# A change to a kernel

A Trainium2 kernel in raw Bass. Each change is traced through the code before it is run; then its result is given, and at the end why.

## The inputs

The reference program's inputs, by name, type and shape:

~~~text
x: float32 [8, 128, 256]
ctx_2048: float32 [8, 128, 256]
mask_Bx1x2048_fk1: float32 [8, 1, 256]
mask_BxS2_bk0: bool [8, 128]
L0_xattn_Wq: float32 [128, 128]
L0_xattn_bq: float32 [128]
L0_xattn_Wk: float32 [128, 128]
L0_xattn_bk: float32 [128]
L0_xattn_Wv: float32 [128, 128]
L0_xattn_bv: float32 [128]
L0_ffn_gate_w: float32 [256, 8]
L0_ffn_gate_b: float32 [8]
L0_ffn_w1: float32 [8, 256, 1024]
L0_ffn_b1: float32 [8, 1024]
L0_ffn_w2: float32 [8, 1024, 256]
L0_ffn_b2: float32 [8, 256]
L1_xattn_context_lens: int32 [1]
L1_xattn_Wq: float32 [256, 256]
L1_xattn_bq: float32 [256]
L1_xattn_gq: float32 [256]
L1_xattn_Wk: float32 [256, 256]
L1_xattn_bk: float32 [256]
L1_xattn_gk: float32 [256]
L1_xattn_Wv: float32 [256, 256]
L1_xattn_bv: float32 [256]
L1_xattn_Wk_img: float32 [256, 256]
L1_xattn_bk_img: float32 [256]
L1_xattn_gk_img: float32 [256]
L1_xattn_Wv_img: float32 [256, 256]
L1_xattn_bv_img: float32 [256]
L1_xattn_Wo: float32 [256, 256]
L1_xattn_bo: float32 [256]
L1_ffn_W1: float32 [1024, 256]
L1_ffn_b1: float32 [1024]
L1_ffn_W2: float32 [256, 1024]
L1_ffn_b2: float32 [256]
L1_ffn_s_act1: float32 [1]
L1_ffn_s_act2: float32 [1]
L2_xattn_Wq: float32 [256, 2048]
L2_xattn_Wk: float32 [256, 2048]
L2_xattn_Wv: float32 [256, 2048]
L2_xattn_Wo: float32 [2048, 256]
L2_ffn_W: float32 [256, 256]
L2_ffn_b: float32 [256]
L2_ffn_lora_A: float32 [8, 16, 256]
L2_ffn_lora_B: float32 [8, 256, 16]
L2_ffn_gate_w: float32 [8, 256]
L2_ffn_gate_b: float32 [8]
L3_ffn_attn_norm_w: float32 [256]
L3_ffn_q_w: float32 [2048, 256]
L3_ffn_k_w: float32 [512, 256]
L3_ffn_v_w: float32 [512, 256]
L3_ffn_o_w: float32 [256, 2048]
L3_ffn_q_norm_w: float32 [128]
L3_ffn_k_norm_w: float32 [128]
L3_ffn_ffn_norm_w: float32 [256]
L3_ffn_gate_w: float32 [8, 256]
L3_ffn_wg: float32 [8, 176, 256]
L3_ffn_wu: float32 [8, 176, 256]
L3_ffn_wd: float32 [8, 256, 176]
~~~

## The kernel

This version passes the check below. Parts that the changes do not touch are left out, as marked.

~~~python
from contextlib import ExitStack
import numpy as np
import concourse.bass as bass
from concourse import mybir
F32 = mybir.dt.float32
BF16 = mybir.dt.bfloat16
U8 = mybir.dt.uint8
U32 = mybir.dt.uint32
I32 = mybir.dt.int32
ALU = mybir.AluOpType
ACT = mybir.ActivationFunctionType
AX = mybir.AxisListType
B, T, D = 8, 128, 256
NT = B * T
KD = D // 128
# ... lines 16 to 44 left out
def build(nc, x, ctx, ctxT, mask, maskT, kvmask, a_wqT, a_wkT, a_wvT, a_bq, a_bk, a_bv, a_sel,
          b_gate, b_gateb, b_w1, b_w2, b_b2, b_upper, b_part, b_steps, c_w, c_bqk, c_gqk, c_bv, c_wo, c_bo, head16,
          d_w1, d_b1, d_w2, d_b2, d_s1, d_s2, e_wq, e_wk, e_wv, e_wo,
# ... lines 48 to 50 left out
    with ex:
# ... lines 52 to 55 left out
        P = ex.enter_context(nc.psum_tensor("P", [128, 8, 512], F32))
# ... lines 57 to 60 left out
        CT = sb("CT", [128, KD, NT + T])
# ... lines 62 to 69 left out
        big1 = sb("big1", [128, 16384])
# ... lines 71 to 120 left out
        def transposes_act(act, s):
            for b in range(B):
                act.wait_ge(tb_pe, B * (s - 1) + b + 1)
                act.activation(XNT[:, :, b * T:b * T + T],
                               P[:, b % 2, 0:256].rearrange("p (k t) -> p k t", k=KD),
                               ACT.Copy).then_inc(tb_ev, 1)
        a2, a3 = Arena(big2), Arena(big3)
        third = Arena(big1)
        third.at = 8192
        QS, KS = ([A.view([128, H, D], BF16) for A in (a2, a2, third)] for _ in range(2))
        PLACED = nc.dram_tensor("placed", (2, 8, 16, D), F32, kind="Internal").ap()
# ... lines 132 to 141 left out
        a1 = Arena(big1)
# ... lines 143 to 158 left out
        SCR = nc.dram_tensor("scr_qk", (B, 3, 2, 128, D), BF16, kind="Internal").ap()
        SCRE = nc.dram_tensor("scr_e", (B, 2, 18, D), BF16, kind="Internal").ap()
        SCR1 = nc.dram_tensor("scr_1", (3, H * D), BF16, kind="Internal").ap()
# ... lines 162 to 170 left out
        k_wts = big1[:, 12288:16384].rearrange("p (g k n) -> p g k n", g=4, k=KD)
# ... lines 172 to 174 left out
        KEYS = nc.dram_tensor("keys_t", (2, 4, 4, 128, 4 * T), F32, kind="Internal").ap()
# ... lines 176 to 191 left out
        def key_take(act, p):
# ... lines 193 to 195 left out
            act.activation(k_out[p], P[:, key_bank(p), :], ACT.Copy).then_inc(k_ev, 1)
# ... lines 197 to 200 left out
        def key_part(pe, p, lo, hi):
            g, r, j = key_place(p)
            if lo == 0:
                if p in (0, 4, 16, 24):
                    pe.wait_ge(k_w[g], 32 if g == 0 else 16)
                if p == 8:
                    pe.wait_ge(k_ct, 16)
# ... lines 208 to 213 left out
            for k in range(KD):
                t = pe.matmul(P[:, key_bank(p), lo:hi], k_wts[:, g, k, 128 * j:128 * j + 128],
                              CT[:, k, 512 * r + lo:512 * r + hi], start=(k == 0), stop=(k == KD - 1))
            if hi == 512:
                t.then_inc(k_pe, 1)
        def s0_loads(sp):
# ... lines 220 to 230 left out
            sp.dma_start(CT[:, :, 0:512], ctxT.rearrange("(k p) n -> p k n", p=128)[:, :, 0:512]).then_inc(k_w[0], 16)
# ... lines 232 to 236 left out
            sp.dma_start(CT[:, :, 512:NT], ctxT.rearrange("(k p) n -> p k n", p=128)[:, :, 512:NT]).then_inc(k_ct, 16)
        def s0_behind(sp, n):
            if n == 0:
                sp.dma_start(X[:, 4:8, :], x.rearrange("b c t -> c b t")[:, 4:8, :]).then_inc(ld_x2, 16)
# ... lines 241 to 442 left out
        def s0_dve(dve):
# ... lines 444 to 483 left out
            for step in range(STEPS + H):
# ... lines 485 to 493 left out
                if n < 2 and h in (5, 7):
                    if (n, h) == (0, 5):
                        dve.wait_ge(ld_x2, 16)
# ... lines 497 to 505 left out
        def s0_act(act):
# ... lines 507 to 514 left out
            def values(n):
# ... lines 516 to 518 left out
                act.activation(Vt.rearrange("p c d -> p (c d)"), P[:, 6, 0:256], ACT.Copy).then_inc(a_ve, 1)
# ... lines 520 to 525 left out
            act.activation(bqs, bqk[:, 0:1], ACT.Copy, scale=float(8.0 ** -0.5)).then_inc(a_tmq, 1)
# ... lines 527 to 542 left out
            def take_sums(m):
# ... lines 544 to 546 left out
                act.activation(AB.rearrange("p s t -> p (s t)"), P[:, 4, :], ACT.Copy).then_inc(a_ab, 1)
            def take_last(s):
# ... lines 549 to 551 left out
                act.activation(AB[:, s, :], P[:, 4 + s, s * D:s * D + D], ACT.Copy).then_inc(a_ab, 1)
# ... lines 553 to 586 left out
            act.activation(Ya, P[:, 7, 0:D], ACT.Copy).then_inc(a_ab, 1)
# ... lines 588 to 653 left out
        w1x = [big1[:, 2056 * u:2056 * u + 2056] for u in range(3)]
        w2x = [big1[:, 6168 + 2048 * u:8216 + 2048 * u].rearrange("p (f d) -> p f d", f=FC) for u in range(3)]
        hT = [big1[:, 12312 + 1024 * u:13336 + 1024 * u].rearrange("p (f t) -> p f t", f=FC) for u in range(2)]
        G2 = big1[:, 0:4096].rearrange("p (b w d) -> p b w d", b=B, w=2)
# ... lines 658 to 692 left out
        XD = nc.dram_tensor("moe_x", (NT, D), F32, kind="Internal").ap()
        YD = nc.dram_tensor("moe_y", (2 * NT + 128 * NB, D), F32, kind="Internal").ap()
# ... lines 695 to 756 left out
        def s1_sp(sp):
# ... lines 758 to 761 left out
                    b_w[j % 3], 16)
            sp.wait_ge(cst_p, 5)
            sp.wait_ge(b_pos, POS0 + 8)
            for j in range(NB):
                e = sp.value_load(eb[0:1, j:j + 1], min_val=0, max_val=NE - 1)
                if j >= 3:
                    sp.wait_ge(b_h, FC * (j - 2))
                weights1(j, e)
                if j == 1:
                    sp.wait_ge(b_xg[0], 16)
                if j >= 3:
                    sp.wait_ge(b_dn, B + j - 2)
                weights2(j, e)
                if j == 6:
                    sp.wait_ge(d_st, 2)
                    sp.dma_start(SCRM, d_am).then_inc(d_ld, 16)
# ... lines 778 to 783 stand in the diff
                sp.dma_start(G2[:, b], YD[0:2 * NT, :].rearrange("(w b p) d -> b p w d", w=2, p=128)[b]).then_inc(
                    b_ga[b // 2][0], 16)
        def experts(eng, body):
            with eng.Fori(0, 3) as i:
                body(i, False)
            body(3, True)
        def ranks_pe(pe, done):
            seen = sel.rearrange("p b e -> p (b e)")
            pe.matmul(P[:, 7, 0:B * NE], upper, seen, start=True, stop=False)
            for b in range(B - 1):
                pe.matmul(P[:, 7, NE * b + NE:B * NE].rearrange("p (b e) -> p b e", e=NE), ones_b,
                          sel[:, b:b + 1, :].broadcast_to([128, B - 1 - b, NE]), start=False, stop=(b == B - 2))
            for b in range(B):
                m = pe.matmul(P[:, 6, 0:NE], ones_b, sel[:, b, :], start=(b == 0), stop=(b == B - 1))
            m.then_inc(done, 1)
        def slots_pe(pe, done):
# ... lines 800 to 862 left out
        def s1_act(act):
# ... lines 864 to 868 left out
            for half in range(2):
                t = act.activation(combT[:, 512 * half:512 * half + 512], P[0:NE, 5 - half, :], ACT.Copy)
# ... lines 871 to 1014 left out
        def before(n, k=1, j=None):
# ... lines 1016 to 1038 left out
        after = Arena(big3)
        after.at = ar3.at
        d_w1f, d_w2f = ar3.view([128, KD, F0]), ar3.view([128, FC, D])
        c_ex, c_pt = ([after.view([128, 8, T]) for _ in range(2)] for _ in range(2))
        low3 = Arena(big3)
        d_w1q, d_w2q = low3.view([128, KD, F0], BF16), low3.view([128, FC, D], BF16)
        d_all = low3.view([128, 2 * 128])
        d_bt = [ar3.view([128, D]) for _ in range(3)] + [sm.view([128, D]) for _ in range(2)]
        d_b2b = d_bt[0]
        d_b1c = sm.view([128, FC])
        d_bs = [sm.view([128, FC]) for _ in range(4)]
        d_sc = sm.view([128, 16])
        d_am = sm.view([128, 2])
        SCRM = nc.dram_tensor("scr_m", (128, 2), F32, kind="Internal").ap()
        (d_ld, d_st, d_q, d_up, d_h, d_hs, d_hq_, d_dn, d_yb, d_acc) = (
            sem("d_" + n) for n in "ld st q up h hs hq dn yb acc".split())
        c_m = [sm.view([128, 8]) for _ in range(2)]
        c_sst, c_vet, c_rst = (sm.view([128, 2, 2]) for _ in range(3))
        (c_ld, c_pj, c_tr, c_s, c_t, c_pv, c_y, c_qkf, c_v, c_qkn, c_mx, c_PTv, c_rz, c_o, c_x, c_ss, c_qkT, c_exp,
         c_PT, c_cb, c_ve, c_rs, c_kbd) = (
# ... lines 1059 to 1064 stand in the diff
        LN23 = {what: i for i, what in enumerate(ORDER)}
        FED = 6
        TURNS23 = []
        TURNED = {}
        for k in range(B + 1):
            TURNS23 += [("attend", k - 1)] * (0 <= k - 1 < B) + [("feed", k - 3)] * (0 <= k - 3 < FED)
            TURNED[k] = 2 * B + len(TURNS23)
        TB23 = {what: 2 * B + i + 1 for i, what in enumerate(TURNS23)}
        FEED_BANK = [7] * FED + [6] * (B - FED)
        def s2_sp(sp):
            sp.wait_ge(xn_ready, 2 * B)
            for dst, src in ((cw, c_w.rearrange("(k p) n -> p k n", p=128)),
                             (cwo, c_wo.rearrange("(k p) n -> p k n", p=128)), (cbqk, rows(c_bqk)),
                             (cgqk, rows(c_gqk)), (cbv, rows(c_bv)), (cbo, rows(c_bo)), (hm, head16)):
                sp.dma_start(dst, src).then_inc(c_ld, 16)
            for dst, src in ((d_w1f, d_w1.rearrange("(k p) f -> p k f", p=128)),
                             (d_w2f, d_w2.rearrange("(f p) d -> p f d", p=128)), (d_b1c, d_b1), (d_b2b, rows(d_b2)),
# ... lines 1082 to 1141 left out
                signed(d_b1c, d_sc[:, 12:13], b1r, b1s, 25)
            elif j == 19:
                limit(d_b2b, d_sc[:, 11:12], b2a_, 30)
            elif j == 20:
                rounded(b2a_, b2r, b2m, 34)
            elif j == 21:
                signed(d_b2b, d_sc[:, 9:10], b2r, b2s, 39)
        QK_BANK, V_BANK = ([4 * (n == 1) + i for n in range(B)] for i in range(2))
        def s23_pe(pe):
            def project_context(n):
                if n >= 2:
                    pe.wait_ge(c_qkT, n)
                    pe.wait_ge(c_v, n)
                if n >= 4:
                    pe.wait_ge(tb_ev, TURNED[n - 3])
                for w, dst in ((1, P[:, QK_BANK[n], D:2 * D]), (2, P[:, V_BANK[n], 0:D])):
# ... lines 1158 to 1163 stand in the diff
                    t = pe.matmul(P[:, QK_BANK[n], 0:D], XNT[:, k, n * T:n * T + T], cw[:, k, 0:D], start=(k == 0),
                                  stop=(k == KD - 1))
                t.then_inc(c_pj, 1)
            def turn_routed(b):
                pe.wait_ge(xn_ready, 2 * B + b + 1)
                if b > 0:
                    pe.wait_ge(tb_ev, B + b)
                for k in range(KD):
                    t = pe.transpose(P[:, 7, k * T:k * T + T], XN[:, b, k * 128:k * 128 + 128], idf[:, :])
                t.then_inc(tb_pe, 1)
            def turn(n):
                pe.wait_ge(c_qkn, n + 1)
                for j in range(4):
                    t = pe.transpose(P[:, QK_BANK[n], j * T:j * T + T], c_qn[:, j // 2, j % 2 * 128:j % 2 * 128 + 128], idf[:, :])
                t.then_inc(c_tr, 1)
            def scores(h):
# ... lines 1180 to 1185 stand in the diff
                if h >= 2:
                    pe.wait_ge(c_PT, h - 1)
                for i in range(2):
                    half = slice(64 * i, 64 * i + 64)
                    t = pe.matmul(P[:, 2 + 2 * c + i, :], c_qT[n % 2][half, c, :], c_kb[n % 2][half, c], start=True,
                                  stop=True)
                t.then_inc(c_s, 1)
            def turn_probs(h):
                pe.wait_ge(c_exp, h + 1)
                for j in range(8):
                    t = pe.transpose(P[:, 2 + 2 * (h % 2) + j // 4, j % 4 * T:j % 4 * T + T], c_ex[h % 2][:, j, :],
                                     idf[:, :])
                t.then_inc(c_t, 1)
            def weigh(h):
                n, c = divmod(h, 2)
                pe.wait_ge(c_PT, h + 1)
# ... lines 1202 to 1236 left out
                        pe.wait_ge(c_x, B)
                    elif n > 0:
                        pe.wait_ge(d_yb, n)
                else:
                    pe.wait_ge(d_h, 2 * n + 1)
                for f in range(4):
                    for k in range(KD):
                        t = pe.matmul(P[:, FEED_BANK[n], f * T:f * T + T],
                                      d_w1q[:, k, 512 * i + 128 * f:512 * i + 128 * f + 128], d_xq[n % 2][:, k, :],
                                      start=(k == 0), stop=(k == KD - 1))
                t.then_inc(d_up, 1)
            def down(n):
                pe.wait_ge(d_hq_, 2 * n + 2)
                for f in range(FC):
                    t = pe.matmul(P[:, FEED_BANK[n], 0:D], d_hq[:, f, :], d_w2q[:, f, :], start=(f == 0), stop=(f == FC - 1))
                t.then_inc(d_dn, 1)
# ... lines 1253 to 1258 stand in the diff
                if 0 <= w + 1 < HALVES:
                    scores(w + 1)
                if 0 <= w < HALVES:
                    turn_probs(w)
                if not odd:
                    if 0 <= k - 1 < B:
                        output(k - 1)
                    if 0 <= k - 3 < B:
                        down(k - 3)
                    if 2 <= k + 2 < B:
                        project_context(k + 2)
                        project_rows(k + 2)
                    elif k == -2:
                        project_rows(0)
                else:
                    if 0 <= k - 1 < B:
                        turn_rows(k, 1)
                    if 0 <= k - 2 < B:
                        up(k - 2, 1)
                    if 0 <= k + 2 < B:
                        turn(k + 2)
                    if k == -2:
                        project_rows(1)
                if not odd and 0 <= k - 2 < B:
                    up(k - 2, 0)
                if 0 <= w < HALVES:
# ... lines 1285 to 1290 stand in the diff
                act.wait_ge(c_t, h + 1)
                if h >= 2:
                    act.wait_ge(c_pv, h - 1)
                bank = 2 + 2 * (h % 2)
                act.activation(c_pt[h % 2].rearrange("p j t -> p (j t)"),
                               P[:, bank:bank + 2, :].rearrange("p a n -> p (a n)"), ACT.Copy).then_inc(c_PT, 1)
            def exps(h):
                act.wait_ge(c_mx, h + 1)
                if h >= 2:
                    act.wait_ge(c_t, h - 1)
                for j in range(8):
                    t = act.activation(c_ex[h % 2][:, j, :], P[:, 2 + 2 * (h % 2) + j // 4, j % 4 * T:j % 4 * T + T],
                                       ACT.Exp, bias=c_m[h % 2][:, j:j + 1])
                t.then_inc(c_exp, 1)
            def squares(n):
                act.wait_ge(c_qkf, n + 1)
# ... lines 1307 to 1313 left out
            def copy_qk(n):
# ... lines 1315 to 1318 left out
                act.activation(c_qT[n % 2].rearrange("p j t -> p (j t)"), P[:, QK_BANK[n], :], ACT.Copy).then_inc(c_qkT, 1)
            def copy_rows(k, bank):
                act.wait_ge(tb_pe, TURNED[k])
                for i, (what, n) in enumerate((("attend", k - 1), ("feed", k - 3))):
                    if (what, n) in TB23:
                        act.activation(XNT[:, :, n * T:n * T + T],
                                       P[:, bank, i * D:i * D + D].rearrange("p (k t) -> p k t", k=KD),
                                       ACT.Copy).then_inc(tb_ev, 1)
            def relu(n, i):
                act.wait_ge(d_up, 2 * n + i + 1)
                if n > 0:
                    act.wait_ge(d_hq_, 2 * n - 1 + i)
                for f in range(4):
                    t = act.activation(d_hf[:, 4 * i + f, :], P[:, FEED_BANK[n], f * T:f * T + T], ACT.Relu,
                                       bias=d_b1c[:, 4 * i + f:4 * i + f + 1], scale=d_sc[:, 12:13])
                t.then_inc(d_h, 1)
            def copy_routed(b):
# ... lines 1336 to 1341 stand in the diff
                k, odd = divmod(w, 2)
                if 0 <= w < HALVES:
                    copy_probs(w)
                if 0 <= w + 1 < HALVES:
                    exps(w + 1)
                if not odd:
                    if 0 <= k - 2 < B:
                        relu(k - 2, 0)
                    if 0 <= k + 2 < B:
                        squares(k + 2)
                else:
                    if 0 <= k + 2 < B:
                        copy_qk(k + 2)
                    if 0 <= k - 1 < B:
                        copy_rows(k, 1)
                    if 0 <= k - 2 < B:
# ... lines 1358 to 1363 stand in the diff
                dve.wait_ge(c_pj, n + 1)
                if n > 0:
                    dve.wait_ge(c_ss, n)
                    dve.wait_ge(c_qkn, n)
                dve.tensor_tensor(c_qk.rearrange("p a d -> p (a d)"), P[:, QK_BANK[n], :], cbqk, ALU.add).then_inc(c_qkf, 1)
            def values(n):
                if n >= 3:
                    dve.wait_ge(c_pv, 2 * n - 4)
                for i in range(2):
                    pair = lambda v: v.rearrange("p (q i d) -> p q i d", i=2, d=16)[:, :, i, :]
                    t = dve.tensor_tensor(c_vp[n % 3].rearrange("p (q i) d -> p q i d", i=2)[:, :, i, 16 * i:16 * i + 16],
                                          pair(P[:, V_BANK[n], 0:D]), pair(cbv), ALU.add)
                t.then_inc(c_v, 1)
            def normalise(n):
                dve.wait_ge(c_rs, n + 1)
                dve.wait_ge(c_qkf, n + 1)
# ... lines 1380 to 1533 left out
        e_wqs = big1[:, 2048:6144].rearrange("p (g k n) -> p g k n", g=4, k=KD)
        e_kr = [big1[:, at:at + 2048].rearrange("p (g j t) -> p g j t", g=4, j=4) for at in (0, 6144)]
        e_wvs = big1[:, 8192:12288].rearrange("p (g k n) -> p g k n", g=4, k=KD)
        e_wos = big1[:, 12288:16384].rearrange("p (h d) -> p h d", h=H)
# ... lines 1538 to 1543 left out
        e_V = [big3[:, 3328:3840], big3[:, 6912:7424]]
        e_mx, e_bi, e_z, e_r = ([sm.view([128, 4]) for _ in range(2)] for _ in range(4))
        (e_ld, e_s, e_qk, e_v, e_t, e_pv, e_y, e_qkT, e_exp, e_PT, e_max, e_bias, e_rz, e_pn, e_vs, e_oT, e_x) = (
# ... lines 1547 to 1554 left out
        (f_ld, f_pj, f_one, f_x1, f_g, f_ex, f_c, f_t, f_T, f_y, f_x2) = (
# ... lines 1556 to 1562 left out
        (m_ld, m_pre, m_sc, m_a, m_b, m_max, m_exp, m_rz, m_rv, m_pn, m_tr, m_T, m_y, m_x) = (
            sem("m_" + n) for n in "ld pre sc a b max exp rz rv pn tr T y x".split())
        h_wks, h_wvs = (big1[:, 1024 * j:1024 * j + 1024].rearrange("p (k n) -> p k n", k=KD) for j in range(2))
        h_wqs = big1[:, 2048:6144].rearrange("p (g k n) -> p g k n", g=4, k=KD)
        h_wos = big1[:, 6144:10240].rearrange("p (h d) -> p h d", h=H)
# ... lines 1568 to 1579 left out
        h_ss, h_sv, h_sr = (sm.view([128, B]) for _ in range(3))
        h_qs, h_qv, h_rq = (sm.view([128, 4, 4]) for _ in range(3))
        h_ks, h_kv, h_rk = (sm.view([128, 4]) for _ in range(3))
        h_mx, h_bi, h_z, h_r = ([sm.view([128, 4]) for _ in range(2)] for _ in range(4))
        h_ys, h_yv, h_yr = (sm.view([128, 1]) for _ in range(3))
        NM = 4 * B
        LAST = NM - 1
        h_pq, h_pkv, h_qt, h_kt, h_s, h_t, h_pv, h_y, i_lg, i_lt, i_up, i_dn = pe_again = (
            a_qk, a_p1, a_p2, a_pv, a_v, a_mt, a_ot, c_pj, c_tr, c_s, c_t, c_pv)
        (h_tab, h_h2, h_r1, h_qrd, h_k1, h_k2, h_krd, h_vs, h_max, h_bias, h_rz, h_pn, h_oT, h_hid, h_x,
         i_LG, i_a, i_acc) = dve_again = (
            a_zero, a_one, a_max, a_m, a_x, a_mp, a_mtc, a_exs, a_free, a_rz, a_o, a_tmq, c_qkf, c_v, c_qkn,
            c_rz, c_mx, c_PTv)
        h_qss, h_kss, h_qT, h_kT, h_exp, h_PT, h_yss, i_lgT, i_sl, h_s0 = act_again = (
            a_e, c_ss, c_qkT, c_exp, c_PT, d_h, b_lgT, b_cTs, b_h, a_ab)
        h_v0, h_r0, h_qve, h_rqs, h_kve, h_rks, h_yve, h_yrs, i_cc = pool_again = (
# ... lines 1596 to 1606 stand in the diff
        h_ld3, HLD30 = a_ldv, 48
        def again(eng, sems):
            for s in sems:
                eng.sem_clear(s)
        def SQUARES_FIRST(m):
            return m < 3 or m % 4 == 1
        def row_at(G, first):
            b, rest = divmod(G - first, 4)
            return b if rest == 0 and 0 <= b < B else None
        ENDS, MEANS, TURNS = [], [], []
        for G in range(4, 2 * NM + 8):
            for what, first in (("full", 5), ("lora", 8), ("memory", 11), ("out", NM + 5)):
                if row_at(G, first) is not None:
                    ENDS.append((what, row_at(G, first)))
            for what, first in (("full", 4), ("lora", 7), ("memory", 10)):
                if row_at(G, first) is not None:
                    MEANS.append((what, row_at(G, first)))
            for what, first in (("grouped", 12), ("memory", 8), ("lora", 5)):
                if row_at(G, first) is not None:
                    TURNS.append((what, row_at(G, first)))
        XN_AT = {what: 5 * B + i + 1 for i, what in enumerate(ENDS)}
        LN_AT = {what: i for i, what in enumerate(MEANS)}
        TB_AT = {what: 4 * B + i + 1 for i, what in enumerate(TURNS)}
        def key_row(sp, b):
            if b >= 2:
# ... lines 1632 to 1647 stand in the diff
            key_row(sp, 1)
        def s57_sp(sp):
            sp.wait_ge(xn_ready, 3 * B + LN23["attend", B - 1] + 1)
# ... lines 1651 to 1656 stand in the diff
                             (h_c, h_cos), (h_sn, h_sin), (h_ca, causal)):
                sp.dma_start(dst, src).then_inc(h_lt, 16)
# ... lines 1659 to 1672 stand in the diff
        def s47_pe(pe, last_rows):
            output2, turn_rows23, up3, down3 = last_rows
            def queries4(m):
                b, g = divmod(m, 4)
                if m > 0:
                    pe.wait_ge(e_qkT, m)
                for j in range(4):
                    for k in range(KD):
                        t = pe.matmul(P[:, 0, j * T:j * T + T], e_wqs[:, g, k, j * 128:j * 128 + 128],
# ... lines 1682 to 1690 stand in the diff
                t.then_inc(e_v, 1)
            def scores4(m):
                pe.wait_ge(e_qkT, m + 1)
                b, g = divmod(m, 4)
                if g == 0:
                    pe.wait_ge(k_rd[b % 2], KRD0 + 16 * (b // 2) + 16)
                if m >= 2:
                    pe.wait_ge(e_exp, m - 1)
                for j in range(4):
                    t = pe.matmul(P[:, 3 + m % 2, j * T:j * T + T], e_q[m % 2][:, j, :], e_kr[b % 2][:, g, j, :],
                                  start=True, stop=True)
                t.then_inc(e_s, 1)
            def turn_probs4(m):
                pe.wait_ge(e_pn, m + 1)
                if m > 0:
                    pe.wait_ge(e_oT, m)
                for j in range(4):
                    t = pe.transpose(P[:, 5, j * T:j * T + T], e_p[m % 2][:, j, :], idf[:, :])
# ... lines 1709 to 1715 stand in the diff
                t.then_inc(e_pv, 1)
            def output4(m):
                b, g = divmod(m, 4)
                pe.wait_ge(e_oT, m + 1)
                if m == 0:
                    pe.wait_ge(tb_ev, TURNED[B])
                if g == 0 and b > 0:
                    pe.wait_ge(e_x, b)
                for j in range(4):
                    t = pe.matmul(P[:, 7, 0:D], e_o[:, j, :], e_wos[:, 4 * g + j, :], start=(g == 0 and j == 0),
                                  stop=(g == 3 and j == 3))
                if g == 3:
                    t.then_inc(e_y, 1)
            def turn_rows(what, b, src):
                for k in range(KD):
                    t = pe.transpose(P[:, 6, k * T:k * T + T], src[:, k * 128:k * 128 + 128], idf[:, :])
# ... lines 1732 to 1756 left out
                    pe.wait_ge(tb_ev, TB_AT["memory", b] - 1)
                    turn_rows("memory", b, XN[:, b, :])
                elif row_at(G, 10) is not None:
                    b = row_at(G, 10)
                    pe.wait_ge(m_pn, b + 1)
                    pe.wait_ge(f_one, min(b + 2, B))
                    pe.transpose(P[:, 6, 0:T], m_t, idf[:, :]).then_inc(m_tr, 1)
            def third(G):
                if row_at(G, 5) is not None:
                    b = row_at(G, 5)
                    pe.wait_ge(tb_ev, TB_AT["lora", b])
                    if b == 0:
                        pe.wait_ge(f_ld, FLD0 + 48)
                    for k in range(KD):
                        t = pe.matmul(P[:, 6, 0:NF], XNT[:, k, b * T:b * T + T], f_ws[:, k, :], start=(k == 0),
                                      stop=(k == KD - 1))
# ... lines 1773 to 1779 stand in the diff
                    pe.wait_ge(tb_ev, TB_AT["memory", b])
                    for k in range(KD):
                        t = pe.matmul(P[:, 6, 0:T], XNT[:, k, b * T:b * T + T], CT[:, k, b * T:b * T + T],
                                      start=(k == 0), stop=(k == KD - 1))
# ... lines 1784 to 1790 stand in the diff
                    pe.wait_ge(h_vs, b)
                pe.wait_ge(tb_ev, TB_AT["grouped", b])
                for k in range(KD):
                    t = pe.matmul(P[:, 1, :], XNT[:, k, b * T:b * T + T], h_wks[:, k, :], start=(k == 0),
                                  stop=(k == KD - 1))
                t.then_inc(h_pkv, 1)
            def values(b):
                pe.wait_ge(h_kT, b + 1)
                for k in range(KD):
                    t = pe.matmul(P[:, 1, :], XNT[:, k, b * T:b * T + T], h_wvs[:, k, :], start=(k == 0),
                                  stop=(k == KD - 1))
                t.then_inc(h_pkv, 1)
            def queries(m):
                b, g = divmod(m, 4)
                if m > 0:
                    pe.wait_ge(h_qss, m)
# ... lines 1807 to 1849 left out
                b, g = divmod(m, 4)
                pe.wait_ge(h_oT, m + 1)
                if m == 0:
                    pe.wait_ge(h_ld3, HLD30 + 32)
                if g == 0 and b > 0:
                    pe.wait_ge(h_hid, b)
                for j in range(4):
                    t = pe.matmul(P[:, 7, 0:D], h_o[:, j, :], h_wos[:, 4 * g + j, :], start=(g == 0 and j == 0),
                                  stop=(g == 3 and j == 3))
                if g == 3:
                    t.then_inc(h_y, 1)
            def turn_fed():
                pe.wait_ge(d_yb, B)
                pe.wait_ge(xn_ready, 5 * B)
                for i in range(B - FED):
                    for k in range(KD):
# ... lines 1866 to 1872 stand in the diff
            values4(0)
            down3(B - 3)
            scores4(0)
            up3(B - 2, 0)
            queries4(1)
            for m in range(NM):
                if m == CLEAR:
                    again(pe, pe_again)
                if m + 1 < NM:
                    scores4(m + 1)
                if m + 2 < NM:
                    queries4(m + 2)
                first(m)
                turn_probs4(m)
                if m == LAST - 1:
                    pe.wait_ge(e_qkT, NM)
# ... lines 1889 to 1891 left out
                if m == LAST:
# ... lines 1893 to 1908 left out
                    values4(m + 1)
                if m == LAST:
                    values(0)
                third(m)
                if m < 2:
                    up3(B - 2 + m, 1 - m)
                if m == 4:
                    turn_fed()
                weigh4(m)
            pe.wait_ge(e_exp, NM)
            pe.wait_ge(h_tab, 2)
            scores(0)
            turn_queries(1)
            pe.wait_ge(h_ld2, HLD20 + 32)
            queries(2)
            for m in range(NM):
# ... lines 1925 to 1931 stand in the diff
                first(NM + m)
                if m == 0:
                    pe.wait_ge(e_oT, NM)
                turn_probs(m)
                second(NM + m)
                if m == 0:
                    output4(LAST)
                if m == 1:
                    pe.wait_ge(e_x, B)
                if m > 0:
                    output(m - 1)
                if m + 2 < NM:
                    turn_queries(m + 2)
                if b + 1 < B and g == 0:
                    keys(b + 1)
                if b + 1 < B and g == 2:
# ... lines 1948 to 1952 left out
                if m - 1 in AHEAD:
                    pe.wait_ge(tb_ev, 7 * B + AHEAD[m - 1] + 1)
                    if AHEAD[m - 1] == 0:
                        pe.wait_ge(i_ld, ILD0 + 16)
# ... lines 1957 to 1972 left out
        def copy_normalised(act, b):
            act.wait_ge(tb_pe, 7 * B + b + 1)
            act.activation(XNT[:, :, b * T:b * T + T], P[:, 6, 0:D].rearrange("p (k t) -> p k t", k=KD),
                           ACT.Copy).then_inc(tb_ev, 1)
        def s47_act(act, last_rows):
            copy_rows23, relu = last_rows
            def copy_qk4(m):
# ... lines 1980 to 1982 left out
                act.activation(e_q[m % 2].rearrange("p j t -> p (j t)"), P[:, 0, :], ACT.Copy).then_inc(e_qkT, 1)
# ... lines 1984 to 1991 left out
            def copy_probs4(m):
                act.wait_ge(e_t, m + 1)
                if m > 0:
                    act.wait_ge(e_pv, m)
                act.activation(e_pt.rearrange("p j t -> p (j t)"), P[:, 5, :], ACT.Copy).then_inc(e_PT, 1)
            def copy_rows(what, b):
                act.wait_ge(tb_pe, TB_AT[what, b])
                act.activation(XNT[:, :, b * T:b * T + T], P[:, 6, 0:D].rearrange("p (k t) -> p k t", k=KD),
                               ACT.Copy).then_inc(tb_ev, 1)
# ... lines 2001 to 2020 left out
            def second(G):
                if row_at(G, 5) is not None:
                    copy_rows("lora", row_at(G, 5))
                elif row_at(G, 7) is not None:
# ... lines 2025 to 2028 left out
                    act.activation(f_xaT, P[:, 6, 0:128], ACT.Copy).then_inc(f_T, 1)
                elif row_at(G, 8) is not None:
                    copy_rows("memory", row_at(G, 8))
                elif row_at(G, 10) is not None:
# ... lines 2033 to 2036 left out
                    act.activation(m_pt, P[:, 6, 0:T], ACT.Copy).then_inc(m_T, 1)
# ... lines 2038 to 2058 left out
            def copy_keys(b):
                act.wait_ge(h_kt, b + 1)
                act.activation(h_kTs.rearrange("p j t -> p (j t)"), P[:, 1, :], ACT.Copy).then_inc(h_kT, 1)
            def copy_queries(m):
                act.wait_ge(h_qt, m + 1)
                act.activation(h_qTs.rearrange("p j t -> p (j t)"), P[:, 3, :], ACT.Copy).then_inc(h_qT, 1)
# ... lines 2065 to 2073 left out
            def copy_probs(m):
# ... lines 2075 to 2077 left out
                act.activation(h_pts.rearrange("p j t -> p (j t)"), P[:, 5, :], ACT.Copy).then_inc(h_PT, 1)
# ... lines 2079 to 2087 left out
            for m in range(NM):
# ... lines 2089 to 2097 left out
                if m == LAST - 1:
                    key_squares(0)
                    query_squares(0)
                if m == LAST:
# ... lines 2102 to 2110 left out
                if m == 4:
                    act.wait_ge(tb_pe, 4 * B)
                    for i in range(B - FED):
                        act.activation(XNT[:, :, (FED + i) * T:(FED + i) * T + T],
                                       P[:, 6, i * D:i * D + D].rearrange("p (k t) -> p k t", k=KD),
                                       ACT.Copy).then_inc(tb_ev, 1)
# ... lines 2117 to 2124 left out
                copy_probs(m)
                if m + 1 < NM:
                    exps(m + 1)
                first(NM + m)
                second(NM + m)
                if m + 2 < NM:
                    copy_queries(m + 2)
                if m + 3 < NM:
                    query_squares(m + 3)
                if b > 0 and g == 0:
                    out_squares(b - 1)
                if b + 1 < B and g == 0:
                    key_squares(b + 1)
                if b + 1 < B and g == 2:
                    copy_keys(b + 1)
            out_squares(B - 1)
# ... lines 2141 to 2147 stand in the diff
            def maxima4(m):
                dve.wait_ge(e_s, m + 1)
                dve.tensor_reduce(e_mx[m % 2], P[:, 3 + m % 2, :].rearrange("p (j t) -> p j t", j=4), AX.X, ALU.max,
                                  negate=True).then_inc(e_max, 1)
                dve.wait_ge(e_max, m + 1)
                if m >= 2:
                    dve.wait_ge(e_exp, m - 1)
                dve.tensor_scalar(e_bi[m % 2], e_mx[m % 2], SCALE, None, ALU.mult).then_inc(e_bias, 1)
            def divide4(m):
                dve.wait_ge(e_exp, m + 1)
                dve.reciprocal(e_r[m % 2], e_z[m % 2]).then_inc(e_rz, 1)
                dve.wait_ge(e_rz, m + 1)
                dve.tensor_tensor(e_p[m % 2], e_p[m % 2], e_r[m % 2].rearrange("p (j a) -> p j a", a=1)
                                  .broadcast_to([128, 4, T]), ALU.mult).then_inc(e_pn, 1)
            def copy_out4(m):
                dve.wait_ge(e_pv, m + 1)
# ... lines 2164 to 2167 left out
            def masks():
# ... lines 2169 to 2174 left out
                dve.wait_ge(f_ld, FLD0 + 48)
# ... lines 2176 to 2352 left out
            for m in range(NM):
# ... lines 2354 to 2357 left out
                if m == LAST:
                    middle(LAST - 1)
                    late(LAST - 1)
# ... lines 2361 to 2369 left out
                if m == LAST - 1:
# ... lines 2371 to 2381 left out
                if m != LAST - 1:
                    middle(m)
                if m == LAST:
                    rotate_queries(1)
                    copy_values(0)
                if m != LAST - 1:
                    late(m)
            copy_out4(LAST)
# ... lines 2390 to 2417 left out
        def s47_pool(pool):
# ... lines 2419 to 2450 left out
            for m in range(NM):
                if m == CLEAR:
                    pool.wait_ge(e_pv, m)
                    again(pool, pool_again)
                    pool.wait_ge(e_pv, m + 1)
                row_rms(m)
                if m == LAST - 1:
                    key_rms(0)
                    query_rms(0)
                if m == LAST:
# ... lines 2461 to 2475 left out
        ir1 = Arena(big1)
# ... lines 2477 to 2486 left out
        NG = len(i_xg)
        k_st, MY0 = i_w[:3] + [m_y], 16 * KP // 4
        IXS0 = [16 * len(range(u, NB, 4)) for u in range(4)] + [0] * 6
        i_rank, IRANK0 = b_lg, 0
        i_tr, ITR0 = b_lt, 1
        i_th, ITH0 = b_cT, 1
        i_pos, IPOS0 = d_hs, 2 * B
        i_y, IY0 = d_yb, B
        i_xt, IXT0 = d_acc, B
        i_hc, IHC0 = e_PT, NM
        i_add, IADD0 = b_acc, 3 * B
        i_xd, IXD0 = d_ld, 128
        def s8_sp(sp):
            def weights1(j, e):
                sp.dma_start(i_w1[j % NW].rearrange("p k n -> p (k n)"),
                             i_wgu[bass.ds(e, 1)].rearrange("a p n -> p (a n)")).then_inc(i_w[j % NW], 16)
            def weights2(j, e):
                sp.dma_start(i_w2[j % NW].rearrange("p c d -> p (c d)"),
                             i_wd[bass.ds(e, 1)].rearrange("a p n -> p (a n)")).then_inc(i_w[j % NW], 16)
            sp.dma_start(i_gs, i_gate.rearrange("(k p) e -> p k e", p=128)).then_inc(i_ld, 16)
            for b in range(B):
                sp.wait_ge(xn_ready, 8 * B + b + 1)
                sp.dma_start(XD[128 * b:128 * b + 128, :], XN[:, b, :]).then_inc(i_xd, 16)
            sp.dma_start(part, b_part).then_inc(m_ld, 16)
            sp.dma_start(steps, rows(b_steps)).then_inc(m_ld, 16)
            sp.wait_ge(cst_p, 6)
            sp.wait_ge(i_pos, IPOS0 + 8)
            for j in range(NB):
                e = sp.value_load(eb[0:1, j:j + 1], min_val=0, max_val=NE - 1)
                if j == 3:
                    sp.wait_ge(i_xs[1], IXS0[1] + 16)
                if j >= NW:
                    sp.wait_ge(i_up, j - NW + 1)
                weights1(j, e)
                if j >= NW:
                    sp.wait_ge(i_dn, j - NW + 1)
                weights2(j, e)
            sp.wait_ge(b_sc, 32 * NB)
# ... lines 2525 to 2589 left out
        def s8_act(act):
# ... lines 2591 to 2597 left out
            def copy_hidden(j):
# ... lines 2599 to 2601 left out
                act.activation(i_hT[j % 2].rearrange("p c t -> p (c t)"), P[0:IC, 2 + j % 2, 0:256],
                               ACT.Copy).then_inc(i_hc, 1)
# ... lines 2604 to 2707 left out
        def _(dve):
# ... lines 2709 to 2721 left out
            dve.memset(CT[:, :, NT:], 0.0)
# ... lines 2723 to 2734 left out
def _layout(i):
# ... lines 2736 to 2754 left out
    out = {
# ... lines 2756 to 2777 left out
        "e_wq": f["L2_xattn_Wq"], "e_wk": f["L2_xattn_Wk"], "e_wv": f["L2_xattn_Wv"], "e_wo": f["L2_xattn_Wo"],
# ... lines 2779 to 2794 left out
def kernel(**inputs):
# ... lines 2796 to 2799 left out
    args = {k: nc.dram_tensor(k, a.shape, mybir.dt.from_np(a.dtype), kind="ExternalInput").ap()
            for k, a in arrays.items()}
    args["out"] = nc.dram_tensor("out", (B, T, D), F32, kind="ExternalOutput").ap()
# ... lines 2803 to 2805 left out
~~~

## The check

Each version is built for the chip and then run in the instruction-level simulator with its race detector on. The run must end, and the outputs must be finite and agree with the reference within bounds. A version can fail by a data race, a semaphore race, a deadlock, NaN or inf, wrong values, a read of memory that it has not written, or a refusal by the build. The simulator fills memory that was never written with NaN and refuses most reads of bytes that still belong to an earlier tile.

## Change 1, to the kernel above

~~~diff
--- before.py
+++ after.py
@@ -778,6 +778,7 @@
                 if j == 7:
                     sp.wait_ge(d_ld, 112)
                     sp.dma_start(d_all, rows(SCRM.rearrange("p a -> (p a)").rearrange("(o n) -> o n", o=1))).then_inc(d_ld, 16)
+            sp.dma_start(v_w, e_wv.rearrange("(k p) n -> p k n", p=128)[:, :, 1024:1536]).then_inc(v_ld, 16)
             sp.wait_ge(b_sc, 16 * NB)
             sp.wait_ge(b_dn, B + NB)
             for b in range(B):
@@ -1059,6 +1060,7 @@
             sem("c_" + n) for n in ("ld pj tr s t pv y qkf v qkn mx PTv rz o x ss qkT exp PT cb ve rs kbd").split())
         HALVES = 2 * B
         WINDOWS = range(-4, 2 * B)
+        EARLY_AT = {-4: (4,), -3: (5,), -2: (6, 7)}
         ORDER = [("attend", 0), ("attend", 1)]
         for m in range(B):
             ORDER += [("attend", m + 2)] * (m + 2 < B) + [("feed", m)]
@@ -1158,6 +1160,15 @@
                     for k in range(KD):
                         pe.matmul(dst, CT[:, k, n * T:n * T + T], cw[:, k, w * D:w * D + D], start=(k == 0),
                                   stop=(k == KD - 1))
+            def early_values(i):
+                if i == 0:
+                    pe.wait_ge(v_ld, VLD0 + 16)
+                if i >= 2:
+                    pe.wait_ge(v_ev, i - 1)
+                for k in range(KD):
+                    t = pe.matmul(P[:, 2 + i % 2, :], CT[:, k, i * T:i * T + T], v_w[:, k, :], start=(k == 0),
+                                  stop=(k == KD - 1))
+                t.then_inc(v_pe, 1)
             def project_rows(n):
                 pe.wait_ge(tb_ev, B + n + 1)
                 for k in range(KD):
@@ -1180,6 +1191,8 @@
                 n, c = divmod(h, 2)
                 pe.wait_ge(c_qkT, n + 1)
                 pe.wait_ge(c_kbd, h + 1)
+                if h == 0:
+                    pe.wait_ge(v_ev, B)
                 if h == 1:
                     pe.wait_ge(c_qkT, 2)
                     pe.wait_ge(c_v, 2)
@@ -1253,6 +1266,8 @@
             pe.wait_ge(c_ld, CLD0 + 112)
             project_context(0)
             project_context(1)
+            for i in range(4):
+                early_values(i)
             turn_routed(0)
             for w in WINDOWS:
                 k, odd = divmod(w, 2)
@@ -1285,6 +1300,8 @@
                     weigh(w)
                 if 1 <= w + 5 < B:
                     turn_routed(w + 5)
+                for i in EARLY_AT.get(w, ()):
+                    early_values(i)
             return output, turn_rows, up, down
         def s23_act(act):
             def copy_probs(h):
@@ -1336,6 +1353,13 @@
                 act.wait_ge(tb_pe, B + b + 1)
                 act.activation(XNT[:, :, b * T:b * T + T], P[:, 7, 0:D].rearrange("p (k t) -> p k t", k=KD),
                                ACT.Copy).then_inc(tb_ev, 1)
+            def early_values(i):
+                act.wait_ge(v_pe, i + 1)
+                act.activation(v_out[i], P[:, 2 + i % 2, :], ACT.Copy).then_inc(v_ev, 1)
+                act.wait_ge(v_ev, i + 1)
+                act.dma_start(VALS[i], v_out[i]).then_inc(v_st, 16)
+            for i in range(4):
+                early_values(i)
             act.wait_ge(d_st, D_READY)
             copy_routed(0)
             for w in WINDOWS:
@@ -1358,6 +1382,8 @@
                         relu(k - 2, 1)
                 if 1 <= w + 5 < B:
                     copy_routed(w + 5)
+                for i in EARLY_AT.get(w, ()):
+                    early_values(i)
             return copy_rows, relu
         def s23_dve(dve):
             def bias(n):
@@ -1596,11 +1622,23 @@
             a_qkf, a_vp, a_p, a_parts, a_cc, c_cb, c_ve, c_rs, a_rt)
         h_ld, h_ld2, h_lt, i_ld, i_z = map(sem, ("h_ld", "h_ld2", "h_lt", "i_ld", "i_z"))
         CLEAR = 6
-        ld_x2, FLD0 = f_ld, 16
+        ld_x2, FLD0 = f_ld, 32
+        v_ld, VLD0 = f_ld, 16
+        v_pe, MT0 = m_T, B
+        v_ev, FT0 = f_T, B
+        v_st = c_PTv
         ld_c2, MLD0 = m_ld, 16
         a_ldm, HLT0 = h_lt, 48
         k_w, CLD0, ELD0, HLD0, HLD20 = [c_ld, e_ld, h_ld, h_ld2], 32, 16, 16, 16
-        k_ct, ILD0 = i_ld, 16
+        k_ct, ILD0 = i_ld, 16 + 16 * B
+        v_rd, VRD0 = i_ld, 16
+        v_w = big1[:, 14360:15384].rearrange("p (k n) -> p k n", k=KD)
+        v_out = [big1[:, 6168 + 512 * i:6680 + 512 * i] for i in range(B)]
+        VALS = nc.dram_tensor("values_g2", (B, 128, 512), F32, kind="Internal").ap()
+        def EARLY(m):
+            return m % 4 == 2
+        def made4(m):
+            return m + 1 - (m + 2) // 4
         k_pe, EY0 = e_y, KP
         k_ev, FEX0 = f_ex, KP
         k_rd, KRD0 = [ld_c, ld_id], 16
@@ -1632,16 +1670,20 @@
                 sp.wait_ge(e_s, 4 * (b - 2) + 4)
             cols = slice(T * (b % 4), T * (b % 4) + T)
             sp.dma_start(e_kr[b % 2], KEYS[b // 4, :, :, :, cols].rearrange("g j p t -> p g j t")).then_inc(k_rd[b % 2], 16)
+        def value_row(sp, b):
+            sp.wait_ge(e_pv, 4 * b + 1)
+            sp.dma_start(e_V[0], VALS[b]).then_inc(v_rd, 16)
         def s4_sp(sp):
             sp.wait_ge(xn_ready, 3 * B)
             for signal in k_st:
                 sp.wait_ge(signal, 16 * KP // 4)
+            sp.wait_ge(v_st, 16 * B)
             wq4 = e_wq.rearrange("(k p) n -> p k n", p=128)
             sp.dma_start(e_wqs[:, 0], wq4[:, :, 0:512]).then_inc(e_ld, 16)
             key_row(sp, 0)
             for g in range(1, 4):
                 sp.dma_start(e_wqs[:, g], wq4[:, :, 512 * g:512 * g + 512]).then_inc(e_ld, 16)
-            for g in range(4):
+            for g in (0, 1, 3):
                 sp.dma_start(e_wvs[:, g], e_wv.rearrange("(k p) n -> p k n", p=128)[:, :, 512 * g:512 * g + 512]
                              ).then_inc(e_ld, 16)
             sp.dma_start(e_wos, e_wo.rearrange("(h p) d -> p h d", p=128)).then_inc(e_ld, 16)
@@ -1651,6 +1693,7 @@
             for dst, src in ((f_ws, f_w.rearrange("(k p) n -> p k n", p=128)), (f_lbs, f_lb), (f_bs, rows(f_bias))):
                 sp.dma_start(dst, src).then_inc(f_ld, 16)
             sp.dma_start(m_u8, rows(kvmask)).then_inc(m_ld, 16)
+            value_row(sp, 0)
             key_row(sp, 2)
             sp.wait_ge(xn_ready, 5 * B)
             for dst, src in ((h_an, rows(h_norm)), (h_fn, rows(i_norm)), (h_qw, rows(h_qn)), (h_kw, rows(h_kn)),
@@ -1659,14 +1702,18 @@
             wq = h_wq.rearrange("(k p) n -> p k n", p=128)
             wo = h_wo.rearrange("(h p) d -> p h d", p=128)
             for b in range(3, B):
+                value_row(sp, b - 2)
                 key_row(sp, b)
+            value_row(sp, B - 2)
             sp.wait_ge(e_s, NM - 4)
             for dst, src in ((h_wks, h_wk), (h_wvs, h_wv)):
                 sp.dma_start(dst, src.rearrange("(k p) n -> p k n", p=128)).then_inc(h_ld, 16)
             for g in range(4):
+                if g == 3:
+                    value_row(sp, B - 1)
                 sp.wait_ge(e_qk, NM - 3 + g)
                 sp.dma_start(h_wqs[:, g], wq[:, :, 512 * g:512 * g + 512]).then_inc(h_ld if g < 2 else h_ld2, 16)
-            sp.wait_ge(e_v, NM - 2)
+            sp.wait_ge(e_v, made4(NM - 3))
             sp.dma_start(h_wos[:, 8:16], wo[:, 8:16]).then_inc(h_ld3, 16)
             sp.wait_ge(e_s, NM)
             sp.dma_start(h_wos[:, 0:8], wo[:, 0:8]).then_inc(h_ld3, 16)
@@ -1682,9 +1729,11 @@
                                       XNT[:, k, b * T:b * T + T], start=(k == 0), stop=(k == KD - 1))
                 t.then_inc(e_qk, 1)
             def values4(m):
+                if EARLY(m):
+                    return
                 b, g = divmod(m, 4)
                 if m > 0:
-                    pe.wait_ge(e_vs, m)
+                    pe.wait_ge(e_vs, made4(m - 1))
                 for k in range(KD):
                     t = pe.matmul(P[:, 2, :], CT[:, k, b * T:b * T + T], e_wvs[:, g, k, :], start=(k == 0),
                                   stop=(k == KD - 1))
@@ -1709,7 +1758,10 @@
                 t.then_inc(e_t, 1)
             def weigh4(m):
                 pe.wait_ge(e_PT, m + 1)
-                pe.wait_ge(e_vs, m + 1)
+                if EARLY(m):
+                    pe.wait_ge(v_rd, VRD0 + 16 * (m // 4) + 16)
+                else:
+                    pe.wait_ge(e_vs, made4(m))
                 for j in range(4):
                     t = pe.matmul(P[:, 5, j * T:j * T + T], e_V[m % 2][:, j * 128:j * 128 + 128], e_pt[:, j, :],
                                   start=True, stop=True)
@@ -1773,7 +1825,7 @@
                     t.then_inc(f_pj, 1)
                 elif row_at(G, 7) is not None:
                     b = row_at(G, 7)
-                    pe.wait_ge(f_T, b + 1)
+                    pe.wait_ge(f_T, FT0 + b + 1)
                     pe.matmul(P[:, 6, 0:D], f_xaT, f_lbs, start=True, stop=True).then_inc(f_y, 1)
                 elif row_at(G, 8) is not None:
                     b = row_at(G, 8)
@@ -1784,7 +1836,7 @@
                     t.then_inc(m_sc, 1)
                 elif row_at(G, 10) is not None:
                     b = row_at(G, 10)
-                    pe.wait_ge(m_T, b + 1)
+                    pe.wait_ge(m_T, MT0 + b + 1)
                     pe.matmul(P[:, 6, 0:D], m_pt, CX[:, b, :], start=True, stop=True).then_inc(m_y, 1)
             def keys(b):
                 if b > 0:
@@ -1866,7 +1918,7 @@
                         t = pe.transpose(P[:, 6, i * D + k * T:i * D + k * T + T], XN[:, FED + i, k * 128:k * 128 + 128],
                                          idf[:, :])
                     t.then_inc(tb_pe, 1)
-            pe.wait_ge(e_ld, ELD0 + 144)
+            pe.wait_ge(e_ld, ELD0 + 128)
             pe.wait_ge(tb_ev, TURNED[B - 1])
             queries4(0)
             output2(B - 1)
@@ -1925,7 +1977,7 @@
                 b, g = divmod(m, 4)
                 if m + 1 < NM:
                     if m == 0:
-                        pe.wait_ge(e_vs, NM)
+                        pe.wait_ge(e_vs, made4(LAST))
                     scores(m + 1)
                 if m + 3 < NM:
                     queries(m + 3)
@@ -2141,7 +2193,9 @@
         def s47_dve(dve, last_rows):
             add2, quantise, feed, apply = last_rows
             def copy_values4(m):
-                dve.wait_ge(e_v, m + 1)
+                if EARLY(m):
+                    return
+                dve.wait_ge(e_v, made4(m))
                 if m >= 2:
                     dve.wait_ge(e_pv, m - 1)
                 dve.tensor_copy(e_V[m % 2], P[:, 2, :]).then_inc(e_vs, 1)
~~~

### Trace

1. The diff, in order.
- s1_sp: one DMA of Wv columns 1024:1536 into v_w (big1 14360:15384), v_ld +16.
- EARLY_AT gives windows -4, -3, -2 the values 4, 5, 6-7.
- s23_pe: early_values(i) writes bank 2+i%2 and increments v_pe. scores(0) gains a wait v_ev >= B. Calls 0..3 come first, the others at window ends.
- s23_act: early_values(i) copies the bank to v_out[i] (big1 6168:10264), increments v_ev, and stores to VALS[i] with v_st.
- Aliases: v_ld on f_ld, v_pe on m_T, v_ev on f_T, v_st on c_PTv, v_rd on i_ld, each but v_st with new bases.
- SP: value_row(b) loads VALS[b] into e_V[0]. A v_st wait opens s4_sp. The e_wvs load of g=2 is dropped. The e_v wait becomes made4(NM-3).
- values4, weigh4, copy_values4: skip or replace m%4==2. Waits use made4, FT0, MT0, and ELD0+128.

2. v_w bytes. hT ends at 12312+2048 = 14360, where v_w starts, so they do not overlap. k_wts g=2,3 cover 14336:16384 and do overlap. SP reaches the load after b_h >= FC*(NB-3), so PE is already in the experts, past any key parts issued before them. The remaining stage 1 views are left out. Later, e_wos (12288:16384) overwrites v_w only after `sp.wait_ge(v_st, 16 * B)`, which implies all eight v_ev and therefore all matmuls.

3. v_out bytes: 6168+8*512 = 10264, inside w2x. Act writes after v_pe, which follows PE's expert reads and c_ld. G2 ends at 4096. e_kr[1] (6144:8192) and e_wvs come after the v_st wait. Each store follows `act.wait_ge(v_ev, i + 1)`. No overlap is left open.

4. Banks 2 and 3. Can early_values(0) meet a stage 1 reader? PE itself waits in stage 1 for b_h up to FC*NB and for b_acc >= B, so those reads are over. Value i waits v_ev >= i-1: i=2 needs 1 (value 0 copied), i=7 needs 6 (value 5 copied). Contexts 0 and 1 use banks 0, 1, 4, 5 and turn_routed uses 7. scores(0) comes at w=-1 and waits v_ev 8, met by the Act copies at the end of w=-2.

5. Deadlock in the windows? Act does 0..3 before the d_st wait, and PE does 0..3 before turn_routed(0). At w=-4 PE runs project_rows(0), turn_routed(1), early 4; Act runs squares(0), copy_routed(1), early 4. At -3 and -2 the two orders match as well. No cycle.

6. made4: 0→1, 1→2, 2→2, 3→3, 29→30-7=23, 31→32-8=24. h_wos[:,8:16] covers 8192:10240, which is e_wvs g=0,1, last read by values4(28) and (29). Count 23 is exactly values4(29). e_ld carries one key load plus 4+3+1 = 8 loads, 128. These agree.

7. e_V[0]. value_row(b) waits e_pv >= 4b+1, so weigh4(4b) has finished. weigh4(4b+2) waits v_rd. copy_values4(4b+4) waits e_pv >= 4b+3. The slot is handed over correctly whenever the v_rd wait really means that load.

8. SP order. value_row(0) precedes key_row(2), and weigh4(2) needs it. value_row(1) follows xn_ready 5B, needed already by turn_fed at m=4, and weigh4(6) needs value_row(1). value_row(5) sits between key_row(6) (e_s 20) and key_row(7) (e_s 24). value_row(7) follows e_qk 31, issued by PE at m=28, before weigh4(30). No deadlock.

9. Aliases. f_ld: 16 (X), then 32, waited by PE before the f loads are issued; FLD0=32 fits. m_T and f_T stand at 8 before their later use, and the printed waits add 8. c_PTv gets 128, waited by SP before e_ld. DVE's clear at m=6 comes after work that depended on e_ld. The printed stage 2 waits use c_PT alone. Some users of these names are left out.

10. i_ld: k_ct gives 16, eight value rows give 128 (144 in all), and i_gs gives 16 (ILD0+16 = 160). The totals agree, but is each increment ordered with the waits? Between value rows it is: value_row(b+1) waits e_pv 4b+5, past weigh4(4b+2), which waited for row b.

11. The last one differs. After value_row(7) SP passes e_qk >= 32 (queries4(31), at m=29), e_v >= 23 (values4(29)) and e_s >= 32, then loads h_wos[:,0:8], and s57_sp ends. s8_sp opens with `sp.dma_start(i_gs, ...).then_inc(i_ld, 16)`, no wait in front. e_s = 32 comes from scores4(31), the first instruction group of PE iteration m=30.

12. weigh4(30) comes at the end of that iteration and waits i_ld >= 16+112+16 = 144. Before value_row(7) the count is 128. With value_row(7) and i_gs both in flight, 144 can be reached with some of either's sixteen increments. None of e_qk, e_v, e_s implies that value_row(7) landed; only weigh4(30) waits for it. Does the shared SP queue order them? The Trainium skill's DMA page says completion is not FIFO per issuing engine, and that two in-flight DMAs on one semaphore let a wait pass before the earlier has landed. Before the change nobody waited on i_ld between k_ct and i_gs, so the early i_gs load did no harm.

13. Could an unseen call stand between s57_sp and s8_sp? The SP block's calls are left out. By the stage numbers, 8 follows 5-7, and i_gs has no guard of its own.

14. Weighing. Windows, banks, slot counts and space hold on the printed lines. What stands out is weigh4(30)'s wait for 144 on i_ld, which i_gs's increments can help meet. In time value_row(7) has about a PE iteration's head start, so values would probably be right, but the ordering is absent on every schedule. The resulting e_V[0] read would also be unordered, behind the semaphore fault. The forecast is a semaphore race.

Verdict before the run: it fails with a semaphore race (chance of passing: 22 in 100).

### Result

The version failed with a semaphore race.

~~~text
SemaphoreRace: PE (I-13502) waits for semaphore $247 i_ld >= 144, which can be met by SP (I-854) (incremented it to 144) and also by SP (I-861) (incremented it to 160): on hardware the wait may pass after either.
~~~

## Trying a fix

Steps 11 and 12 found it. I-854 is `value_row(sp, B - 1)`, whose increments end at 144; I-861 is the `i_gs` load, ending at 160; I-13502 is the wait in `weigh4(30)`. A repair can hold `i_gs` until row 7's full count has arrived.

~~~diff
--- before.py
+++ after.py
@@ -2558,4 +2558,5 @@
                 sp.dma_start(i_w2[j % NW].rearrange("p c d -> p (c d)"),
                              i_wd[bass.ds(e, 1)].rearrange("a p n -> p (a n)")).then_inc(i_w[j % NW], 16)
+            sp.wait_ge(v_rd, VRD0 + 16 * B)
             sp.dma_start(i_gs, i_gate.rearrange("(k p) e -> p k e", p=128)).then_inc(i_ld, 16)
             for b in range(B):
~~~

The new wait asks for 16 + 128 = 144, which `k_ct` and the eight value rows supply before `i_gs` is issued. The increments of `i_gs` are then ordered after all those that `weigh4(30)` counts, so they cannot meet its wait. Row 7 needs only e_pv 29, so no cycle appears, and ILD0 + 16 stays 160. The remaining risk is a second fault among left-out users of `f_T`, `m_T` or `c_PTv`. A pass is likely. Chance of passing: 86 in 100.

The patched version passed the check.

The pass confirms that waiting for row 7's full count before `i_gs` removes the race; the patched version was not run on a chip. It cures the fault and gives up only the overlap of the two loads. A wait for `e_pv` >= 31 at the same line would also do: it puts the increments of `i_gs` after the wait in `weigh4(30)`. "Row 7 needs only e_pv 29" is false: SP also passes `e_qk` >= 31 first, which PE supplies at m = 28, so no cycle follows.

## Why change 1 failed

The message names the wait and the two loads that can meet it, and the Trainium skill's DMA page gives the reason: engines finish independently, so increments of a second DMA in flight on one semaphore can let the wait pass while parts of `e_V[0]` are stale. A chip is exposed too (not run). Before the change the `i_gs` line was the same, but no printed wait on `i_ld` lay between 16 and the one for `i_gs` itself.

The trace in hindsight. The forecast was right, for the right cause. Steps 10 to 12 decided it: totals that agree (16 + 128 + 16 = 160) were still tested for ordering. The result settles the doubt in step 13: no left-out wait orders the increments of `i_gs` behind those of row 7 or behind the wait in `weigh4(30)`. Step 2, on key parts preceding the experts, and step 9, on other users of the aliased names, rested partly on left-out lines. The patched version keeps those lines and adds only the one wait, so the simulator raises nothing against them; that settles nothing about a chip.

To carry over. When a change puts a series of DMA loads on a semaphore that a later load already uses, check for each wait that, before the next load on that semaphore is issued, either the wait has been met or the increments that it counts have all arrived; matching totals do not show this.
